# Reordering the per-batch tail of the tensor, scalar and vector streams: key-value transposes, third hidden slice with the normaliser matmuls, kvT evacuation, and rank bookkeeping

A Trainium2 kernel in raw Bass, reviewed for correctness before it was run.

## The reference

~~~python
import numpy as np
import jax
import jax.numpy as jnp
def _softmax(x, axis=-1):
    return jax.nn.softmax(x, axis=axis)
def _gelu(x):
    return jax.nn.gelu(x, approximate=True)
def _silu(x):
    return jax.nn.silu(x)
def _sigmoid(x):
    return jax.nn.sigmoid(x)
def _layernorm(x, axis=-1, eps=1e-05):
    m = jnp.mean(x, axis=axis, keepdims=True)
    v = jnp.var(x, axis=axis, keepdims=True)
    return (x - m) / jnp.sqrt(v + eps)
def _scatter_add(tgt, idx, src, axis=0):
    return tgt.at[idx].add(src)
def _segment_sum(src, seg, n):
    return jax.ops.segment_sum(src, seg, n)
kernel_name = 'mk_prb_d1_jaxref_r4_58ec1c'
def setup_inputs(seed: int=0):
    np.random.seed(seed)
    _w = jnp.asarray
    def _L0_attn_setup():
        import jax, jax.numpy as jnp
        import numpy as np
        NUM_HEADS = 16
        D_MODEL = 256
        HEAD_DIM = D_MODEL // NUM_HEADS
        EPS = 1e-06
        def _feature_map(x):
            return jax.nn.elu(x) + 1.0
        key = jax.random.key(seed)
        ks = jax.random.split(key, 9)
        B, S, D = (4, 2048, D_MODEL)
        scale = 1.0 / np.sqrt(D)
        inputs_q = jax.random.normal(ks[0], (B, S, D), dtype=jnp.float32)
        Wq = jax.random.normal(ks[1], (D, D), dtype=jnp.float32) * scale
        Wk = jax.random.normal(ks[2], (D, D), dtype=jnp.float32) * scale
        Wv = jax.random.normal(ks[3], (D, D), dtype=jnp.float32) * scale
        Wo = jax.random.normal(ks[4], (D, D), dtype=jnp.float32) * scale
        bq = jnp.zeros((D,), jnp.float32)
        bk = jnp.zeros((D,), jnp.float32)
        bv = jnp.zeros((D,), jnp.float32)
        bo = jnp.zeros((D,), jnp.float32)
        return {'inputs_q': inputs_q, 'Wq': Wq, 'bq': bq, 'Wk': Wk, 'bk': bk, 'Wv': Wv, 'bv': bv, 'Wo': Wo, 'bo': bo}
    _L0_attn_in = _L0_attn_setup()
    def _L0_ffn_setup():
        import jax, jax.numpy as jnp
        import numpy as np
        MODEL_DIM = 256
        HIDDEN = 512
        NUM_GROUPS = 2
        EXPERTS_PER_GP = 4
        NUM_EXPERTS = NUM_GROUPS * EXPERTS_PER_GP
        TOP_K = 2
        B, T = (2, 512)
        def _swiglu(x):
            a, b = jnp.split(x, 2, axis=-1)
            return jax.nn.silu(a) * b
        key = jax.random.key(seed)
        ks = jax.random.split(key, 7)
        s = 0.02
        return {'x': jax.random.normal(ks[0], (B, T, MODEL_DIM), jnp.float32), 'w_in': jax.random.normal(ks[1], (HIDDEN * 2, MODEL_DIM), jnp.float32) * s, 'w_out': jax.random.normal(ks[2], (MODEL_DIM, HIDDEN), jnp.float32) * s, 'w1': jax.random.normal(ks[3], (HIDDEN * 2, MODEL_DIM), jnp.float32) * s, 'w2': jax.random.normal(ks[4], (NUM_EXPERTS, MODEL_DIM, HIDDEN), jnp.float32) * s, 'wg': jax.random.normal(ks[5], (NUM_GROUPS, MODEL_DIM), jnp.float32) * s, 'we': jax.random.normal(ks[6], (NUM_EXPERTS, MODEL_DIM), jnp.float32) * s, 'gb': jnp.zeros((NUM_GROUPS,), jnp.float32), 'eb': jnp.zeros((NUM_EXPERTS,), jnp.float32)}
    _L0_ffn_in = _L0_ffn_setup()
    _d = {'L0_attn_inputs_q': _L0_attn_in['inputs_q'], 'L0_attn_Wq': _L0_attn_in['Wq'], 'L0_attn_bq': _L0_attn_in['bq'], 'L0_attn_Wk': _L0_attn_in['Wk'], 'L0_attn_bk': _L0_attn_in['bk'], 'L0_attn_Wv': _L0_attn_in['Wv'], 'L0_attn_bv': _L0_attn_in['bv'], 'L0_attn_Wo': _L0_attn_in['Wo'], 'L0_attn_bo': _L0_attn_in['bo'], 'L0_ffn_w_in': _L0_ffn_in['w_in'], 'L0_ffn_w_out': _L0_ffn_in['w_out'], 'L0_ffn_w1': _L0_ffn_in['w1'], 'L0_ffn_w2': _L0_ffn_in['w2'], 'L0_ffn_wg': _L0_ffn_in['wg'], 'L0_ffn_we': _L0_ffn_in['we'], 'L0_ffn_gb': _L0_ffn_in['gb'], 'L0_ffn_eb': _L0_ffn_in['eb']}
    _x0 = _d['L0_attn_inputs_q']
    _d['L0_attn_inputs_q'] = jax.random.normal(jax.random.fold_in(jax.random.key(seed), 1), (16, 512, 256), dtype=_x0.dtype)
    del _x0
    return _d
def reference(L0_attn_inputs_q, L0_attn_Wq, L0_attn_bq, L0_attn_Wk, L0_attn_bk, L0_attn_Wv, L0_attn_bv, L0_attn_Wo, L0_attn_bo, L0_ffn_w_in, L0_ffn_w_out, L0_ffn_w1, L0_ffn_w2, L0_ffn_wg, L0_ffn_we, L0_ffn_gb, L0_ffn_eb):
    def _L0_attn_ref(inputs_q, Wq, bq, Wk, bk, Wv, bv, Wo, bo):
        import jax, jax.numpy as jnp
        import numpy as np
        NUM_HEADS = 16
        D_MODEL = 256
        HEAD_DIM = D_MODEL // NUM_HEADS
        EPS = 1e-06
        def _feature_map(x):
            return jax.nn.elu(x) + 1.0
        B, S, D = inputs_q.shape
        H, Dh = (NUM_HEADS, HEAD_DIM)
        q = (inputs_q @ Wq + bq).reshape(B, S, H, Dh)
        k = (inputs_q @ Wk + bk).reshape(B, S, H, Dh)
        v = (inputs_q @ Wv + bv).reshape(B, S, H, Dh)
        q = _feature_map(q)
        k = _feature_map(k)
        kv = jnp.einsum('bkhd,bkhm->bhdm', k, v)
        out = jnp.einsum('bqhd,bhdm->bqhm', q, kv)
        normalizer = jnp.einsum('bqhd,bkhd->bqh', q, k)
        normalizer = jnp.maximum(normalizer, EPS)
        out = out / normalizer[..., None]
        out = out.reshape(B, S, D)
        return out @ Wo + bo
    def _L0_ffn_ref(x, w_in, w_out, w1, w2, wg, we, gb, eb):
        import jax, jax.numpy as jnp
        import numpy as np
        MODEL_DIM = 256
        HIDDEN = 512
        NUM_GROUPS = 2
        EXPERTS_PER_GP = 4
        NUM_EXPERTS = NUM_GROUPS * EXPERTS_PER_GP
        TOP_K = 2
        B, T = (2, 512)
        def _swiglu(x):
            a, b = jnp.split(x, 2, axis=-1)
            return jax.nn.silu(a) * b
        Bs, Ts, C = x.shape
        S = Bs * Ts
        flat = x.reshape(S, C)
        shared = _swiglu(flat @ w_in.T) @ w_out.T
        g_probs = jax.nn.softmax(flat @ wg.T + gb, axis=-1)
        g_idx = jnp.argmax(g_probs, axis=-1)
        e_logits = flat @ we.T + eb
        egid = jnp.arange(NUM_EXPERTS) // EXPERTS_PER_GP
        masked = jnp.where(g_idx[:, None] == egid[None, :], e_logits, -jnp.inf)
        e_probs = jax.nn.softmax(masked, axis=-1)
        g_prob = jnp.take_along_axis(g_probs, g_idx[:, None], axis=1)
        p_expert = e_probs * g_prob
        topv, topi = jax.lax.top_k(p_expert, TOP_K)
        w_se = jnp.zeros((S, NUM_EXPERTS), x.dtype).at[jnp.arange(S)[:, None], topi].add(topv)
        h = _swiglu(flat @ w1.T)
        routed = jnp.zeros_like(shared)
        for e in range(NUM_EXPERTS):
            routed = routed + h * w_se[:, e:e + 1] @ w2[e].T
        return (shared + routed).reshape(Bs, Ts, C)
    x = L0_attn_inputs_q
    xn = _layernorm(x, axis=-1)
    x = x + _L0_attn_ref(xn, L0_attn_Wq, L0_attn_bq, L0_attn_Wk, L0_attn_bk, L0_attn_Wv, L0_attn_bv, L0_attn_Wo, L0_attn_bo) + _L0_ffn_ref(xn, L0_ffn_w_in, L0_ffn_w_out, L0_ffn_w1, L0_ffn_w2, L0_ffn_wg, L0_ffn_we, L0_ffn_gb, L0_ffn_eb)
    return x
_drawn_inputs = setup_inputs
def setup_inputs(seed=0):
    import zlib
    import numpy as np
    out = dict(_drawn_inputs(seed))
    spreads = {'L0_attn_bq': (0.0, 2.0),
     'L0_attn_bk': (0.0, 2.0),
     'L0_attn_bv': (0.0, 0.8),
     'L0_attn_bo': (0.0, 0.8),
     'L0_ffn_gb': (0.0, 0.8),
     'L0_ffn_eb': (0.0, 0.8)}
    factors = {'L0_attn_Wq': 55.32,
     'L0_attn_Wk': 28.52,
     'L0_ffn_w1': 8.0,
     'L0_ffn_w2': 8.0,
     'L0_ffn_wg': 8.0,
     'L0_ffn_we': 8.0,
     'L0_attn_Wv': 8.0,
     'L0_attn_Wo': 5.575,
     'L0_ffn_w_in': 8.0,
     'L0_ffn_w_out': 8.0}
    for name, (base, spread) in spreads.items():
        noise = np.random.default_rng([zlib.crc32(name.encode()), seed]).standard_normal(out[name].shape)
        drawn = base * np.exp(spread * noise) if base else spread * noise
        out[name] = jnp.asarray(drawn.astype(out[name].dtype))
    for name, factor in factors.items():
        out[name] = (out[name] * factor).astype(out[name].dtype)
    return out
~~~

## The kernel before

This version passed the check below.

Parts that the change does not touch are left out, as marked.

~~~python
import numpy as np
import concourse.bass as bass
from concourse import mybir
from contextlib import ExitStack
def layer_program(nc, x, w_k, w_v, w_q, w_o, w_in, w_out, w_exp, w_rt, b_q, b_v, b_k, b_o, b_rt,
                  c_ident, c_tri, c_head, c_heads, c_spread, c_row, c_before, c_part, out):
    f32, f32r, bf16, i32 = mybir.dt.float32, mybir.dt.float32r, mybir.dt.bfloat16, mybir.dt.int32
    ALU = mybir.AluOpType
    ACT = mybir.ActivationFunctionType
    AX = mybir.AxisListType.X
    P = 128
    B, S, D = 16, 512, 256
    N = B * S
    TB = S // P
    DC = D // P
    HC = 4
    E = 8
    NCLS = 12
    NSLOT = 32
    NT = 76
    NG = NT // TB
    SENT = NCLS * N
    ROWS = SENT + P
    UNIT = (2 * 1024 + E * HC * D) // B
    EPS_LN, EPS_N = 1e-5, 1e-6
    xn_d = nc.dram_tensor("xn_d", (N + P, D), f32, kind="Internal").ap()
    base_d = nc.dram_tensor("base_d", (N + P, D), f32, kind="Internal").ap()
    tab_d = nc.dram_tensor("tab_d", (ROWS, 4), i32, kind="Internal").ap()
    ctx = ExitStack()
    with ctx:
        def sb(name, shape, dt):
            return ctx.enter_context(nc.sbuf_tensor(name, shape, dt))
        def sem(name):
            return ctx.enter_context(nc.semaphore(name))
        def pair(name, shape):
            return sb(name + "_hi", shape, f32r), sb(name + "_lo", shape, f32r)
        KL = D + 10
        wkv_hi, wkv_lo = pair("wkv", [P, DC, KL + D])
        wq_hi, wq_lo = pair("wq", [P, DC, D])
        win_hi, win_lo = pair("win", [P, DC, 1024])
        wout_hi, wout_lo = pair("wout", [P, HC, D])
        wexp_hi, wexp_lo = pair("wexp", [P, B * UNIT])
# ... lines 43 to 68 left out
        NROW = 16 + 3 * NSLOT
# ... lines 70 to 125 left out
        bank = [ctx.enter_context(nc.psum_tensor(f"bank{i}", [P, 512], f32)) for i in range(8)]
# ... lines 127 to 143 left out
        q_done = sem("q_done")
        hid_done = sem("hid_done")
        acc_done = sem("acc_done")
        rt_done = sem("rt_done")
# ... lines 148 to 154 left out
        ek_rdy = sem("ek_rdy")
        eq_rdy = sem("eq_rdy")
        ex_rdy = sem("ex_rdy")
        neg_rdy = sem("neg_rdy")
# ... lines 159 to 164 left out
        tlo = sem("tlo")
        kb_rdy = sem("kb_rdy")
        phik_rdy = sem("phik_rdy")
        phiq_rdy = sem("phiq_rdy")
        lg_rdy = sem("lg_rdy")
        oh_rdy = sem("oh_rdy")
        gate_rdy = sem("gate_rdy")
        kvm_rdy = sem("kvm_rdy")
        var_rdy = sem("var_rdy")
# ... lines 174 to 208 left out
        def wait(e, s, n):
            if not isinstance(n, int) or n > 0:
                e.wait_ge(s, n)
        def wait_apart(e, s, n):
            wait(e, s, n)
            if not isinstance(n, int):
                e.sem_inc(passed, 1)
        def rounds(e, body, n):
# ... lines 217 to 224 left out
        stage = [
# ... lines 226 to 228 left out
            (by_chunk(expt[:, 0, :], D), w_q, wq_hi[:, :, :], wq_lo[:, :, :]),
            (flat(phik), w_in[:, 0, :], win_hi[:, 0, :], win_lo[:, 0, :]),
            (flat(phiq), w_in[:, 1, :], win_hi[:, 1, :], win_lo[:, 1, :]),
            (by_chunk(flat(gated), D), w_out, wout_hi[:, :, :], wout_lo[:, :, :]),
        ]
# ... lines 234 to 243 left out
        def _(sp):
# ... lines 245 to 256 left out
            sp.dma_start(base_d[N:N + P, :], zero_rows).then_inc(fill_st, 16)
            def load_store(b, last):
                wait(sp, wexp_split, b)
                sp.dma_start(wstage[:, :], w_exp[:, bass.ds(b * UNIT, UNIT)]).then_inc(w_ld, 16)
                if not last:
                    sp.wait_ge(res_rdy, b + 1)
                    sp.wait_ge(xn_rdy, b + 1)
# ... lines 264 to 289 left out
        def _(pe):
            def transposes(banks, done, free_sem, free_of, ready, ready_n):
                pe.wait_ge(ready, ready_n)
                for c in range(DC):
                    wait(pe, free_sem[c], free_of[c])
                    for t in range(TB):
                        mm = pe.transpose(bank[banks[c]][:, t * P:(t + 1) * P], xn[:, t, c * P:(c + 1) * P], ident[:, :])
                    mm.then_inc(done, 1)
            def normaliser(k):
                t, c = k // DC, k % DC
                return pe.matmul(bank[6][:, 16 * t:16 * t + 16], phiq[:, c, t * P:(t + 1) * P], khead[:, c, :],
                                 start=(c == 0), stop=(c == DC - 1))
            def hidden(j, banks, frees, w_hi, w_lo, done, beside=None):
                for half in range(2):
                    if half == 0:
                        wait(pe, frees[0][0], frees[0][1])
                    else:
                        wait(pe, frees[1][0], frees[1][1])
                    lo = half * 512 + j * P
                    for c in range(DC):
                        mm = mm3(pe, bank[banks[half]][:, :], w_hi[:, c, lo:lo + P], w_lo[:, c, lo:lo + P],
                                 xnT_hi[:, c, :], xnT_lo[:, c, :], c == 0, c == DC - 1)
                        if beside is not None:
                            for k in range(2):
                                small = beside(4 * half + 2 * c + k)
                if beside is not None:
                    small.then_inc(nb_done, 1)
                mm.then_inc(done, 1)
            def batch(b, last):
                for t in range(TB):
                    if t == 0:
                        pe.wait_ge(tlo, DC * (b + 1))
                        wait(pe, sil_rdy, HC * b)
                    elif t == 1:
                        wait(pe, gate_rdy, HC * b)
                    x_hi, x_lo = xnT_hi[:, :, t * P:(t + 1) * P], xnT_lo[:, :, t * P:(t + 1) * P]
                    for c in range(DC):
                        mm = mm3(pe, bank[t][:, 0:KL], x_hi[:, c, :], x_lo[:, c, :],
                                 wkv_hi[:, c, 0:KL], wkv_lo[:, c, 0:KL], c == 0, c == DC - 1)
                    mm.then_inc(k_done, 1)
                    if t == 0:
                        wait(pe, qn_rdy, DC * b)
                    elif t == 2:
                        pe.wait_ge(kb_rdy, TB * b + 1)
                    for c in range(DC):
                        mm = mm3(pe, bank[7 if t < 2 else 0][:, (t % 2) * D:(t % 2 + 1) * D], x_hi[:, c, :], x_lo[:, c, :],
                                 wkv_hi[:, c, KL:KL + D], wkv_lo[:, c, KL:KL + D], t % 2 == 0 and c == 0, c == DC - 1, True)
                    if t % 2 == 1:
                        mm.then_inc(v_done, 1)
                for o in range(DC):
                    if o == 0:
                        wait(pe, mlo_rdy, b)
                    else:
                        wait(pe, base_rdy, DC * b - 1)
                    for c in range(DC):
                        mm = mm3(pe, bank[4 + o][:, :], wq_hi[:, c, o * P:(o + 1) * P], wq_lo[:, c, o * P:(o + 1) * P],
                                 xnT_hi[:, c, :], xnT_lo[:, c, :], c == 0, c == DC - 1)
                    mm.then_inc(q_done, 1)
                hidden(0, (6, 7), ((base_rdy, DC * b), (v_rdy, 2 * b + 1)), win_hi, win_lo, hid_done)
                pe.wait_ge(phik_rdy, 2 * (b + 1))
                pe.wait_ge(v_rdy, 2 * (b + 1))
                for c in range(DC):
                    for t in range(TB):
                        mm = pe.matmul(bank[2][:, c * (P + 1):(c + 1) * (P + 1)], phik[:, t, c * P:(c + 1) * P], v[:, t, c, :],
                                       start=(c == 0 and t == 0), stop=(t == TB - 1), skip_group_check=True)
                mm.then_inc(acc_done, 1)
                hidden(1, (0, 1), ((v_rdy, 2 * (b + 1)), (kb_rdy, TB * b + 2)), win_hi, win_lo, hid_done)
                pe.wait_ge(kvm_rdy, b + 1)
                pe.wait_ge(eq_rdy, DC * (b + 1))
                for c in range(DC):
                    mm = pe.transpose(bank[5][:, c * P:(c + 1) * P], kvm[:, c, :], ident[:, :])
                mm.then_inc(kvt_done, 1)
                pe.wait_ge(phiq_rdy, DC * (b + 1))
                pe.wait_ge(gate_rdy, HC * b + 1)
                hidden(2, (3, 4), ((kb_rdy, TB * (b + 1)), (eq_rdy, DC * b + 1)), win_hi, win_lo, hid_done, normaliser)
                hidden(3, (0, 1), ((sil_rdy, HC * b + 2), (gate_rdy, HC * b + 2)), win_hi, win_lo, hid_done)
                pe.wait_ge(rn_rdy, b + 1)
                for t in range(TB):
                    mm = pe.transpose(bank[7][0:32, t * P:(t + 1) * P], rn[:, t, :], ident[:, :])
                mm.then_inc(nb_done, 1)
                pe.wait_ge(oh_rdy, b + 1)
                pe.wait_ge(kvT_rdy, b + 1)
                W = NSLOT
                pe.matmul(bank[5][:, 256:256 + TB * W], triones[:, 0, :], oh[:, :, :].rearrange("p t c -> p (t c)"),
                          start=True, stop=False, skip_group_check=True)
                for n in range(TB, 0, -1):
                    o = 256 + (TB + 1 - n) * W
                    mm = pe.matmul(bank[5][:, o:o + n * W], triones[:, 1, :], oh[:, 0:n, :].rearrange("p t c -> p (t c)"),
                                   start=False, stop=(n == 1), skip_group_check=True)
                mm.then_inc(rt_done, 1)
                pe.wait_ge(gate_rdy, HC * b + 3)
                for c in range(DC):
                    mm = pe.matmul(bank[4][:, c * D:(c + 1) * D], kvT[:, c, :], wo[:, c, :], start=True, stop=True)
                mm.then_inc(m_done, 1)
                if not last:
                    transposes((2, 3), t_done, (kvm_rdy, sil_rdy), (b + 1, HC * b + 3), xn_rdy, b + 2)
                else:
                    pe.wait_ge(info_rdy, 1)
                    for n in range(3):
                        mm = pe.matmul(bank[2][0:1, n * NT:(n + 1) * NT], info[0:NT, n:n + 1], ident[0:NT, 0:NT],
                                       start=True, stop=True)
                    mm.then_inc(info_done, 1)
                pe.wait_ge(rhi_rdy, b + 1)
                for c in range(DC):
                    mm = pe.matmul(bank[6 + c][:, :], spread[:, c, :], rsplit, start=True, stop=True)
                    mm.then_inc(nb_done, 1)
                def y(t):
                    return bank[5 + t // 2][:, (t % 2) * D:(t % 2 + 1) * D]
                pe.wait_ge(rank_rd, b + 1)
                pe.wait_ge(hlo_rdy, HC * b + 3)
                for t in range(TB):
                    if t == 2:
                        pe.wait_ge(qn_rdy, DC * b + 1)
                    for j in range(HC - 1):
                        mm3(pe, y(t), h_hi[:, j, t * P:(t + 1) * P], h_lo[:, j, t * P:(t + 1) * P],
                            wout_hi[:, j, :], wout_lo[:, j, :], t % 2 == 0 and j == 0, False, True)
                pe.wait_ge(mlo_rdy, b + 1)
                pe.wait_ge(qlo_rdy, DC * (b + 1))
                for t in range(TB):
                    for c in range(DC):
                        mm3(pe, y(t), qn_hi[:, c, t * P:(t + 1) * P], qn_lo[:, c, t * P:(t + 1) * P],
                            m_hi[:, c, :], m_lo[:, c, :], False, False, True)
                pe.wait_ge(hlo_rdy, HC * (b + 1))
                for t in range(TB):
                    mm = mm3(pe, y(t), h_hi[:, 3, t * P:(t + 1) * P], h_lo[:, 3, t * P:(t + 1) * P],
                             wout_hi[:, 3, :], wout_lo[:, 3, :], False, True, True)
                    if t % 2 == 1:
                        mm.then_inc(y_done, 1)
            pe.wait_ge(const_set, 3)
            pe.wait_ge(setup_ld, 16 * (13 + len(stage)))
            transposes((2, 3), t_done, (t_done, t_done), (0, 0), xn_rdy, 1)
            pe.wait_ge(w_split, 1)
            rounds(pe, batch, B)
            w1_hi = wexp_hi[:, 0:2048].rearrange("p (c n) -> p c n", c=DC)
            w1_lo = wexp_lo[:, 0:2048].rearrange("p (c n) -> p c n", c=DC)
            pe.wait_ge(wexp_split, B)
            pe.wait_ge(infoi_rdy, 1)
            pe.wait_ge(tlo, DC * B)
            transposes((1, 2), st_done, (gate_rdy, infoi_rdy), (HC * B, 1), xs_ld, 16 * TB)
            def group(g, last):
                pe.wait_ge(stlo, DC * (g + 1))
                def experts(t):
                    return [pe.value_load(info_i[0:1, n, bass.ds(g * TB + t, 1)], min_val=0, max_val=(E - 1) * HC * D)
                            for n in range(2)]
                hidden(0, (0, 1), ((sgate, HC * g), (stlo, DC * g + 1)), w1_hi, w1_lo, shid_done)
                at = [experts(0)]
                hidden(1, (2, 3), ((stlo, DC * (g + 1)), (ysum, TB * g - 3)), w1_hi, w1_lo, shid_done)
                at.append(experts(1))
                if isinstance(g, int) and g == 0:
                    pe.wait_ge(base_rdy, DC * B)
                hidden(2, (4, 5), ((ysum, TB * g - 2), (ysum, TB * g - 1)), w1_hi, w1_lo, shid_done)
                at.append(experts(2))
                hidden(3, (6, 0), ((ysum, TB * g), (ssil, HC * g + 1)), w1_hi, w1_lo, shid_done)
                at.append(experts(3))
                if not last:
                    transposes((1, 2), st_done, (sgate, ssil), (HC * g + 1, HC * g + 2), xs_ld, 16 * TB * (g + 2))
                free = ((sgate, HC * g + 2), (ssil, HC * g + 3), (sgate, HC * g + 3), (ssil, HC * g + 4))
                def second(t, js, start, stop):
                    for n in range(2):
                        for j in js:
                            off = at[t][n] + (2048 + j * D)
                            r_hi = wexp_hi[:, bass.ds(off, D)]
                            r_lo = wexp_lo[:, bass.ds(off, D)]
                            mm = mm3(pe, bank[3 + t][:, n * D:(n + 1) * D], h_hi[:, j, t * P:(t + 1) * P],
                                     h_lo[:, j, t * P:(t + 1) * P], r_hi, r_lo, start and n == 0 and j == 0, stop, True)
                    return mm
                pe.wait_ge(shlo, HC * g + 3)
                for t in range(TB):
                    pe.wait_ge(*free[t])
                    second(t, range(HC - 1), True, False)
                pe.wait_ge(shlo, HC * (g + 1))
                for t in range(TB):
                    second(t, (HC - 1,), False, True).then_inc(sw_done, 1)
            rounds(pe, group, NG)
        @block.scalar
        def _(act):
            act.wait_ge(setup_ld, 16 * (13 + len(stage)))
            for buf, _, hi, _ in stage:
                act.copy(hi, buf).then_inc(w_round, 1)
            def t_high(b):
                for c in range(DC):
                    act.wait_ge(t_done, DC * b + c + 1)
                    wait(act, hid_done, HC * b)
                    act.copy(xnT_hi[:, c, :], bank[2 + c][:, :]).then_inc(thi, 1)
            def silu(j, n, hid, gate_bank, lo_prev, sil, first_wait=None):
                act.wait_ge(hid, n + 1)
                wait(act, lo_prev, n - 1)
                act.activation(gated[:, j % 2, :], bank[gate_bank][:, :], ACT.Silu).then_inc(sil, 1)
            def high(j, n, gate, hhi):
                act.wait_ge(gate, n + 1)
                act.copy(h_hi[:, j, :], gated[:, j % 2, :]).then_inc(hhi, 1)
            def batch(b, last):
                for i in range(2):
                    act.wait_ge(v_done, 2 * b + i + 1)
                    wait(act, acc_done, b)
                    act.copy(v[:, 2 * i:2 * i + 2, :, 0:P],
                             bank[7 if i == 0 else 0][:, :].rearrange("p (t c n) -> p t c n", t=2, c=DC)).then_inc(v_rdy, 1)
                    act.wait_ge(kb_rdy, TB * b + 2 * i + 2)
                    wait(act, phiq_rdy, DC * (b - 1) + i + 1)
                    src = kb[:, 2 * i:2 * i + 2, :].rearrange("p t n -> p (t n)")
                    act.activation(expt[:, i, :], src, ACT.Relu, scale=-1.0).then_inc(neg_rdy, 1)
                    act.wait_ge(neg_rdy, 4 * b + i + 1)
                    act.activation(expt[:, i, :], expt[:, i, :], ACT.Exp, scale=-1.0).then_inc(ek_rdy, 1)
                for o in range(DC):
                    act.wait_ge(q_done, DC * b + o + 1)
                    act.wait_ge(phik_rdy, 2 * b + o + 1)
                    act.activation(expt[:, o, :], bank[4 + o][:, :], ACT.Relu, bias=nbq[:, o:o + 1], scale=-1.0).then_inc(neg_rdy, 1)
                    act.activation(relut[:, o, :], bank[4 + o][:, :], ACT.Relu, bias=bq[:, o:o + 1])
                    act.wait_ge(neg_rdy, 4 * b + o + 3)
                    act.activation(expt[:, o, :], expt[:, o, :], ACT.Exp, scale=-1.0).then_inc(eq_rdy, 1)
                act.wait_ge(lg_rdy, b + 1)
                act.activation(ex[:, :, :], lg[:, :, :], ACT.Exp).then_inc(ex_rdy, 1)
                wait(act, y_done, DC * b)
                gates = (6, 0, 3, 0)
                for j in range(HC):
                    silu(j, HC * b + j, hid_done, gates[j], hlo_rdy, sil_rdy)
                    if j == 3:
                        act.wait_ge(nb_done, 4 * b + 2)
                        act.copy(rsplit, bank[7][0:32, :]).then_inc(rhi_rdy, 1)
                        act.wait_ge(m_done, b + 1)
                        act.copy(m_hi[:, :, :].rearrange("p c n -> p (c n)"), bank[4][:, :]).then_inc(mhi_rdy, 1)
                    high(j, HC * b + j, gate_rdy, hhi_rdy)
                    if j == 1:
                        act.wait_ge(kvt_done, b + 1)
                        act.copy(kvT[:, :, :].rearrange("p c n -> p (c n)"), bank[5][:, 0:DC * P]).then_inc(kvT_rdy, 1)
                if not last:
                    t_high(b + 1)
                for c in range(DC):
                    act.wait_ge(qn_rdy, DC * b + c + 1)
                    act.copy(qn_hi[:, c, :], qn[:, c, :]).then_inc(qhi_rdy, 1)
            t_high(0)
            act.wait_ge(fill_st, 16 * (NCLS + 3))
            rounds(act, batch, B)
            def st_high(g):
                for c in range(DC):
                    act.wait_ge(st_done, DC * g + c + 1)
                    wait(act, shid_done, HC * g)
                    act.copy(xnT_hi[:, c, :], bank[1 + c][:, :]).then_inc(sthi, 1)
            def group(g, last):
                gates = (0, 2, 4, 6)
                wait(act, sw_done, TB * g)
                for j in range(HC):
                    silu(j, HC * g + j, shid_done, gates[j], shlo, ssil)
                    high(j, HC * g + j, sgate, shhi)
                if not last:
                    st_high(g + 1)
            act.wait_ge(hid_done, HC * B)
            act.wait_ge(y_done, DC * B)
            act.wait_ge(hlo_rdy, HC * B)
            st_high(0)
            rounds(act, group, NG)
        @block.vector
        def _(dve):
            LN_LINKS, RT_LINKS, RK_LINKS = 2, 25, 3
            PER = LN_LINKS + RT_LINKS + RK_LINKS
            state = [0, 0]
            def start(n):
                state[:] = n, 0
            def link(ins):
                ins.then_inc(v_link, 1)
                state[1] += 1
                dve.wait_ge(v_link, state[0] + state[1])
            def norm(b):
                dve.wait_ge(x_ld, 16 * (b + 1))
                for t in range(TB):
                    ins = dve.bn_stats(stats[:, t, :], xt[:, t, :])
                link(ins)
                if not isinstance(b, int):
                    dve.sem_inc(passed, 1)
                for t in range(TB):
                    ins = dve.bn_aggr(mv[:, t, :], stats[:, t, :])
                link(ins)
                dve.tensor_scalar(var[:, :], mv[:, :, 1], EPS_LN, None, ALU.add).then_inc(var_rdy, 1)
            def normalise(b):
                dve.wait_ge(rstd_rdy, b + 1)
                wait(dve, xn_st, 16 * b)
                wait(dve, t_done, DC * b)
                for t in range(TB):
                    ins = dve.tensor_scalar(xn[:, t, :], xt[:, t, :], mv[:, t, 0:1], rstd[:, t:t + 1], ALU.subtract, ALU.mult)
                ins.then_inc(xn_rdy, 1)
            def t_low(b):
                for c in range(DC):
                    dve.wait_ge(thi, DC * b + c + 1)
                    dve.tensor_tensor(xnT_lo[:, c, :], bank[2 + c][:, :], xnT_hi[:, c, :].bitcast(f32), ALU.subtract).then_inc(tlo, 1)
            def logits_in(b):
                dve.wait_ge(kb_rdy, TB * (b + 1))
                link(dve.tensor_tensor(lmax[:, :, 0], lg[:, :, 0], lg[:, :, 1], ALU.max))
                link(dve.tensor_reduce(lmax[:, :, 1:3], lg[:, :, 2:10].rearrange("p t (g e) -> p t g e", g=2), AX, ALU.max))
# ... lines 578 to 620 left out
            def ranks_in(b):
                dve.wait_ge(rt_done, b + 1)
                dve.tensor_tensor(rank[:, :, :], rank_bank, run[:, :].unsqueeze(1).broadcast_to([P, TB + 1, NSLOT]),
                                  ALU.add).then_inc(rank_rd, 1)
            def ranks(b):
                dve.wait_ge(rank_rd, b + 1)
                link(dve.tensor_copy(run[:, :], rank[:, TB, :]))
# ... lines 628 to 632 left out
                dve.tensor_tensor(gated[:, j % 2, :], gated[:, j % 2, :], bank[up_bank][:, :], ALU.mult).then_inc(out_sem, 1)
            def batch(b, last):
                start(LN_LINKS + PER * b)
                def k_in(t):
                    dve.wait_ge(k_done, TB * b + t + 1)
                    dve.tensor_tensor(kb[:, t, :], bank[t][:, 0:D], bk[:, :], ALU.add)
                    dve.tensor_tensor(lg[:, t, :], bank[t][:, D:KL], brt[:, :], ALU.add).then_inc(kb_rdy, 1)
                def phi_k(i):
                    dve.wait_ge(ek_rdy, 2 * b + i + 1)
                    wait(dve, acc_done, b)
                    dve.scalar_tensor_tensor(phik[:, 2 * i:2 * i + 2, :].rearrange("p t n -> p (t n)"),
                                             kb[:, 2 * i:2 * i + 2, :].rearrange("p t n -> p (t n)"), 0.0,
                                             expt[:, i, :], ALU.max, ALU.add).then_inc(phik_rdy, 1)
                for t in range(TB):
                    k_in(t)
                phi_k(0)
                logits_in(b)
                phi_k(1)
                for o in range(DC):
                    dve.wait_ge(eq_rdy, DC * b + o + 1)
                    wait(dve, nb_done, 4 * (b - 1) + 1)
                    dve.tensor_tensor(phiq[:, o, :], expt[:, o, :], relut[:, o, :], ALU.add).then_inc(phiq_rdy, 1)
                probabilities(b)
                gate(0, HC * b, hid_done, 7, sil_rdy, gate_rdy)
                acc = bank[2][:, 0:DC * (P + 1)].rearrange("p (c n) -> p c n", c=DC)
                dve.wait_ge(acc_done, b + 1)
                dve.tensor_copy(ksum[:, :], acc[:, :, P]).then_inc(kstep, 1)
                dve.wait_ge(kstep, 5 * b + 1)
                for c in range(DC):
                    dve.tensor_scalar(khead[:, c, :], heads[:, c, :], ksum[:, c:c + 1], None, ALU.mult)
                for c in range(DC):
                    ins = dve.scalar_tensor_tensor(kvm[:, c, :], bv[:, c, :], ksum[:, c:c + 1], acc[:, c, 0:P],
                                                   ALU.mult, ALU.add)
                ins.then_inc(kstep, 1)
                dve.wait_ge(kstep, 5 * b + 2)
                dve.tensor_tensor(kvm[:, :, :], kvm[:, :, :], head[:, :].unsqueeze(1).broadcast_to([P, DC, P]),
                                  ALU.mult).then_inc(kvm_rdy, 1)
                wait(dve, rt_done, b)
                best_two(b)
                gate(1, HC * b + 1, hid_done, 1, sil_rdy, gate_rdy)
                if not last:
                    norm(b + 1)
                dve.wait_ge(nb_done, 4 * b + 1)
                whole, high_part = rn[:, :, 16:32], rn[:, :, 0:16]
                dve.tensor_scalar(whole, bank[6][:, 0:64].rearrange("p (t h) -> p t h", t=TB), EPS_N, None, ALU.max).then_inc(kstep, 1)
                dve.wait_ge(kstep, 5 * b + 3)
                dve.reciprocal(whole, whole).then_inc(kstep, 1)
                dve.wait_ge(kstep, 5 * b + 4)
                dve.tensor_copy(high_part.bitcast(f32r), whole).then_inc(kstep, 1)
                dve.wait_ge(kstep, 5 * b + 5)
                dve.tensor_tensor(whole, whole, high_part, ALU.subtract).then_inc(rn_rdy, 1)
                gate(2, HC * b + 2, hid_done, 4, sil_rdy, gate_rdy)
                if not last:
                    normalise(b + 1)
                table_rows(b)
                ranks_in(b)
                if last:
                    ranks(b)
                    tile_list()
                dve.wait_ge(mhi_rdy, b + 1)
                mflat = "p c n -> p (c n)"
                dve.tensor_tensor(m_lo[:, :, :].rearrange(mflat), bank[4][:, :], m_hi[:, :, :].rearrange(mflat).bitcast(f32),
                                  ALU.subtract).then_inc(mlo_rdy, 1)
                gate(3, HC * b + 3, hid_done, 1, sil_rdy, gate_rdy)
                if not last:
                    ranks(b)
                for c in range(DC):
                    dve.wait_ge(nb_done, 4 * b + 3 + c)
                    dve.tensor_tensor(qn[:, c, :], phiq[:, c, :], bank[6 + c][:, :], ALU.mult).then_inc(qn_rdy, 1)
                for c in range(DC):
                    dve.wait_ge(qhi_rdy, DC * b + c + 1)
                    dve.tensor_tensor(qn_lo[:, c, :], qn[:, c, :], qn_hi[:, c, :].bitcast(f32), ALU.subtract).then_inc(qlo_rdy, 1)
                if not last:
                    t_low(b + 1)
                else:
                    dve.wait_ge(info_done, 1)
                    dve.tensor_copy(info_i[:, :, :].rearrange("p n t -> p (n t)"), bank[2][0:1, 0:3 * NT]).then_inc(infoi_rdy, 1)
                dve.wait_ge(res_rdy, b + 1)
                for n in range(2):
                    dve.wait_ge(y_done, DC * b + n + 1)
                    part_ = res[:, 2 * n:2 * n + 2, :].rearrange("p t d -> p (t d)")
                    dve.tensor_tensor(part_, part_, bank[5 + n][:, :], ALU.add).then_inc(base_rdy, 1)
            def tile_list():
                dve.wait_ge(x_ld, 16 * (B + 1))
                dve.wait_ge(v_link, LN_LINKS + PER * (B - 1) + RT_LINKS + RK_LINKS)
                def step(ins, k):
                    ins.then_inc(t_link, 1)
                    dve.wait_ge(t_link, k)
                step(dve.tensor_tensor(cnt[:, :], run[:, :], slot_row, ALU.subtract), 1)
                step(dve.tensor_scalar(cnt[:, :], cnt[:, :], float(P - 1), None, ALU.add), 2)
                step(dve.tensor_copy(cnt_i[:, :], cnt[:, :]), 3)
                step(dve.tensor_single_scalar(cnt_i[:, :], cnt_i[:, :], 7, ALU.arith_shift_right), 4)
                step(dve.tensor_copy(cnt[:, :], cnt_i[:, :]), 5)
                big = kb[:, :, :].rearrange("p t n -> p (t n)").rearrange("p (a c) -> p a c", a=NSLOT)
                step(dve.tensor_tensor(big, before,
                                       cnt[:, :].unsqueeze(1).broadcast_to([P, NSLOT, NSLOT]), ALU.mult), 6)
                step(dve.tensor_reduce(first[:, :], big, AX, ALU.add), 7)
                step(dve.tensor_tensor(cnt[:, :], cnt[:, :], first[:, :], ALU.add), 8)
                step(dve.tensor_scalar(memb[:, :], first[:, :], part, None, ALU.is_le), 9)
                step(dve.tensor_scalar(cnt[:, :], cnt[:, :], part, None, ALU.is_gt), 10)
                step(dve.tensor_tensor(memb[:, :], memb[:, :], cnt[:, :], ALU.mult), 11)
                step(dve.tensor_tensor(memt[:, 0, :], memb[:, :], slot_ea, ALU.mult), 12)
                step(dve.tensor_tensor(memt[:, 1, :], memb[:, :], slot_eb, ALU.mult), 13)
                step(dve.tensor_scalar(first[:, :], first[:, :], -float(P), part128, ALU.mult, ALU.add), 14)
                step(dve.tensor_tensor(first[:, :], first[:, :], slot_row, ALU.add), 15)
                step(dve.tensor_scalar(first[:, :], first[:, :], -float(SENT), None, ALU.add), 16)
                step(dve.tensor_tensor(memt[:, 2, :], memb[:, :], first[:, :], ALU.mult), 17)
                step(dve.tensor_reduce(info[:, 0:3], memt, AX, ALU.add), 18)
                dve.tensor_scalar(info[:, 2:3], info[:, 2:3], float(SENT), None, ALU.add).then_inc(info_rdy, 1)
            dve.wait_ge(setup_ld, 16 * (13 + len(stage)))
            dve.tensor_scalar(nbq[:, :], bq[:, :], -1.0, None, ALU.mult)
            dve.memset(triones[:, 1, :], 1.0)
            dve.memset(v[:, :, :, P:P + 1], 1.0)
            dve.tensor_copy(triones[:, 0, :], tri_f)
            dve.tensor_copy(spread[:, :, :], spread_f)
            dve.tensor_copy(run[:, :], slot_row)
            dve.tensor_copy(tok[:, :], tok0).then_inc(const_set, 1)
            dve.wait_ge(const_set, 3)
            start(0)
            norm(0)
            normalise(0)
            for n, (buf, _, hi, lo) in enumerate(stage):
                dve.wait_ge(w_round, n + 1)
                ins = dve.tensor_tensor(lo, buf, hi.bitcast(f32), ALU.subtract)
                if n == 3:
                    dve.wait_ge(thi, DC)
                    t_low(0)
            ins.then_inc(w_split, 1)
            rounds(dve, batch, B)
            def st_low(g):
                for c in range(DC):
                    dve.wait_ge(sthi, DC * g + c + 1)
                    dve.tensor_tensor(xnT_lo[:, c, :], bank[1 + c][:, :], xnT_hi[:, c, :].bitcast(f32), ALU.subtract).then_inc(stlo, 1)
            def group(g, last):
                ups = (1, 3, 5, 0)
                for j in range(HC):
                    gate(j, HC * g + j, shid_done, ups[j], ssil, sgate)
                    dve.wait_ge(shhi, HC * g + j + 1)
                    dve.tensor_tensor(h_lo[:, j, :], gated[:, j % 2, :], h_hi[:, j, :].bitcast(f32), ALU.subtract).then_inc(shlo, 1)
                if not last:
                    st_low(g + 1)
                dve.wait_ge(bs_ld, 16 * TB * (g + 1))
# ... lines 775 to 787 left out
        def _(pool):
# ... lines 789 to 797 left out
            def low(j, n, hhi, hlo):
                pool.wait_ge(hhi, n + 1)
                pool.tensor_tensor(h_lo[:, j, :], gated[:, j % 2, :], h_hi[:, j, :].bitcast(f32), ALU.subtract).then_inc(hlo, 1)
            def batch(b, last):
                wait(pool, base_st, 16 * b)
                pool.wait_ge(x_ld, 16 * (b + 1))
# ... lines 804 to 806 left out
                low(1, HC * b + 1, hhi_rdy, hlo_rdy)
                if not last:
                    reciprocal_root(b + 1)
                low(2, HC * b + 2, hhi_rdy, hlo_rdy)
# ... lines 811 to 848 left out
            pool.wait_ge(base_st, 16 * B)
            def group(g, last):
                if not last:
                    tokens(g + 1)
                if not isinstance(g, int) or g:
                    scatter(g - 1)
                bases(g)
# ... lines 856 to 858 left out
def constants():
    P, D, N = 128, 256, 8192
# ... lines 861 to 882 left out
def kernel(**inputs):
# ... lines 884 to 912 left out
    args = [nc.dram_tensor(k, v.shape, mybir.dt.from_np(v.dtype), kind="ExternalInput").ap() for k, v in arrays.items()]
    args.append(nc.dram_tensor("out", (8192, 256), mybir.dt.float32, kind="ExternalOutput").ap())
# ... lines 915 to 918 left out
~~~

## The change

The change fills waiting time in each batch. The tensor engine now runs the third hidden slice, with the normaliser matmuls threaded through it, before it transposes the masked key-value product, so it need not stall for `kvm` first. The scalar engine evacuates the transposed product one gate later to match. The vector engine produces `qn` before the rank bookkeeping, so the output matmuls that need `qn` can start earlier.

~~~diff
--- before.py
+++ after.py
@@ -353,16 +353,16 @@
                         mm = pe.matmul(bank[2][:, c * (P + 1):(c + 1) * (P + 1)], phik[:, t, c * P:(c + 1) * P], v[:, t, c, :],
                                        start=(c == 0 and t == 0), stop=(t == TB - 1), skip_group_check=True)
                 mm.then_inc(acc_done, 1)
                 hidden(1, (0, 1), ((v_rdy, 2 * (b + 1)), (kb_rdy, TB * b + 2)), win_hi, win_lo, hid_done)
-                pe.wait_ge(kvm_rdy, b + 1)
-                pe.wait_ge(eq_rdy, DC * (b + 1))
-                for c in range(DC):
-                    mm = pe.transpose(bank[5][:, c * P:(c + 1) * P], kvm[:, c, :], ident[:, :])
-                mm.then_inc(kvt_done, 1)
                 pe.wait_ge(phiq_rdy, DC * (b + 1))
                 pe.wait_ge(gate_rdy, HC * b + 1)
                 hidden(2, (3, 4), ((kb_rdy, TB * (b + 1)), (eq_rdy, DC * b + 1)), win_hi, win_lo, hid_done, normaliser)
+                pe.wait_ge(kvm_rdy, b + 1)
+                pe.wait_ge(eq_rdy, DC * (b + 1))
+                for c in range(DC):
+                    mm = pe.transpose(bank[5][:, c * P:(c + 1) * P], kvm[:, c, :], ident[:, :])
+                mm.then_inc(kvt_done, 1)
                 hidden(3, (0, 1), ((sil_rdy, HC * b + 2), (gate_rdy, HC * b + 2)), win_hi, win_lo, hid_done)
                 pe.wait_ge(rn_rdy, b + 1)
                 for t in range(TB):
                     mm = pe.transpose(bank[7][0:32, t * P:(t + 1) * P], rn[:, t, :], ident[:, :])
@@ -508,9 +508,9 @@
                         act.copy(rsplit, bank[7][0:32, :]).then_inc(rhi_rdy, 1)
                         act.wait_ge(m_done, b + 1)
                         act.copy(m_hi[:, :, :].rearrange("p c n -> p (c n)"), bank[4][:, :]).then_inc(mhi_rdy, 1)
                     high(j, HC * b + j, gate_rdy, hhi_rdy)
-                    if j == 1:
+                    if j == 2:
                         act.wait_ge(kvt_done, b + 1)
                         act.copy(kvT[:, :, :].rearrange("p c n -> p (c n)"), bank[5][:, 0:DC * P]).then_inc(kvT_rdy, 1)
                 if not last:
                     t_high(b + 1)
@@ -693,13 +693,13 @@
                 mflat = "p c n -> p (c n)"
                 dve.tensor_tensor(m_lo[:, :, :].rearrange(mflat), bank[4][:, :], m_hi[:, :, :].rearrange(mflat).bitcast(f32),
                                   ALU.subtract).then_inc(mlo_rdy, 1)
                 gate(3, HC * b + 3, hid_done, 1, sil_rdy, gate_rdy)
-                if not last:
-                    ranks(b)
                 for c in range(DC):
                     dve.wait_ge(nb_done, 4 * b + 3 + c)
                     dve.tensor_tensor(qn[:, c, :], phiq[:, c, :], bank[6 + c][:, :], ALU.mult).then_inc(qn_rdy, 1)
+                if not last:
+                    ranks(b)
                 for c in range(DC):
                     dve.wait_ge(qhi_rdy, DC * b + c + 1)
                     dve.tensor_tensor(qn_lo[:, c, :], qn[:, c, :], qn_hi[:, c, :].bitcast(f32), ALU.subtract).then_inc(qlo_rdy, 1)
                 if not last:
~~~

## The check

The check is the build for the chip, then a run in the instruction-level simulator with its race detector on. The run must end, and the outputs must be finite and agree with the reference within bounds. The ways it can end:

A. it passes
B. a data race: two accesses to the same memory (SBUF, PSUM or DRAM) that nothing orders, a PSUM bank conflict among them
C. a semaphore race: a wait that different increments can meet, or an increment or clear that is not ordered with a wait and can change what the wait sees
D. deadlock or hang: instructions wait on each other for ever, whether the build finds the cycle, the simulator stops, or the run times out
E. NaN or inf turns up in an output or on the way
F. wrong values: finite, but they differ from the reference by more than the check allows
G. a read of memory that was never written or still holds another tile's data, or an access out of bounds
H. the build refuses the kernel: no space, an operand or instruction that the hardware rules do not allow, or a check of the builder such as low-precision accumulation
I. the chip stops the program with an error

## The review, before the run

**Normaliser operands (least trusted).** `hidden(2, ..., normaliser)` issues `pe.matmul(bank[6][:, 16 * t:16 * t + 16], phiq[:, c, ...], khead[:, c, :], ...)`.
- `phiq` is covered by `pe.wait_ge(phiq_rdy, DC * (b + 1))`.
- `khead` is written on the vector engine by `dve.tensor_scalar(khead[:, c, :], heads[:, c, :], ksum[:, c:c + 1], None, ALU.mult)`, which carries no increment. It is published only by later instructions: the `kvm` step on `kstep`, then `kvm_rdy`.
- The old code waited `kvm_rdy >= b + 1` before `hidden(2)`, and that also covered `khead`. The wait now sits after `hidden(2)`.

The nearest waits left ahead of the normalisers in trip b=0 are these:
- `phiq_rdy >= 2`: incremented before `probabilities(b)`, so before `khead`.
- `gate_rdy >= 1`: incremented by `gate(0, ...)`, which precedes `dve.wait_ge(acc_done, b + 1)`, the `ksum` copy and both `khead` writes.
- `kb_rdy >= 4` and, before the second half, `eq_rdy >= 1`: both earlier still.
- `hidden(1)` waited `v_rdy >= 2` and `kb_rdy >= 2`, also earlier.

No path runs from the `khead` write to the matmul read. The second half adds only the `eq_rdy` wait, so all eight normaliser matmuls are exposed. The same holds in every trip.

**Timing of that pair.** Both engines are released at about the same moment, the end of `gate(0)`. The tensor engine first runs one `mm3` of 512 columns. The vector engine runs a two-column copy, a `kstep` wait and two 16-column multiplies. The data may well arrive in time, so values can be right by luck. A detector that goes by ordering still reports it. If the read came first, trip 0 would meet unwritten memory and later trips the previous batch's `khead`.

**`khead` the other way.** Next trip's write follows `dve.wait_ge(nb_done, 4 * b + 1)` in vector order, so write-after-read is safe.

**`kvm` and bank 5.** The moved transposes keep `kvm_rdy >= b + 1` and `eq_rdy >= DC * (b + 1)`. The query readers of bank 5 have therefore finished and `kvm` is complete. The next `kvm` write follows `acc_done`, which is later in tensor order. Safe.

**`kvT`.** The copy at `j == 2` waits `kvt_done >= b + 1`, one increment per trip as before. The tensor engine waits `kvT_rdy` before the rank matmuls reuse bank 5 and before the `kvT` matmuls. Safe.

**Deadlock.** `high(2)` needs gate 2, which needs `rn_rdy`, which needs `nb_done >= 4b + 1` from `hidden(2)`. None of these needs `kvT`. `hidden(3)` needs only the first two silus and gates. No cycle.

**Banks 3, 4, 6 and 2.** Banks 3 and 4 keep their frees. Bank 6's gate half is read by `silu(0)`, and `gate_rdy >= HC*b + 1` implies that read is done. Bank 2 is rewritten by the transposes only after `kvm_rdy`, so `acc` stays intact.

**`ranks(b)` after `qn`.** `rank_rd` is incremented in `ranks_in`, which did not move. No `link` call lies in the `qn` loop, so the order and totals of `v_link` (2 + 25 + 3 per trip) are unchanged. `qn` waits `nb_done` 4b+3 and 4b+4, which depend on `rhi_rdy` and not on `ranks`. The last trip still calls `ranks` before `tile_list`. Safe.

**Counts and numerics.** `nb_done` still gets 1 + 1 + 2 = 4 per trip, in the same order. `hid_done` and `kvt_done` counts are unchanged. No shape, dtype or arithmetic changes.

The one open suspicion is not closed by any line: the read of `khead` on the tensor engine lost its ordering against the vector write.

Chances: A 4%, B 88%, C 1%, D 1%, E 2%, F 1%, G 3%, H 0%, I 0%.
Forecast: B.

## The result

The version failed with a data race.

~~~text
RaceCondition: Single-core race (core 0)
WRITE(khead) without proper synchronization with prior op READ(khead) which is PE instruction #104, but this WRITE is only synchronized with PE instructions through #88.
Prior Instruction I-450 :  PE Matmult out=[dt.float32@bank6_set:[[512, 128], [1, 16]]] in=[dt.float32@khead_set:[[32, 128], [1, 16]], dt.float32@phiq_set:[[1024, 128], [1, 128]]] start_tensor_calc=True stop_tensor_calc=False tile_size=(128, 128) tile_position=(0, 0) 
Current Instruction I-3145 : DVE TensorScalarPtr wait:S[kstep]>=1 out=[dt.float32@khead_set:[[32, 128], [1, 16]]] in=[dt.float32@heads_set:[[32, 128], [1, 16]], dt.float32@ksum_set:[[2, 128], [1, 1]]] op0=AluOpType.mult reverse0=False op1=AluOpType.bypass reverse1=False apply_transpose=False is_tensor_scalar_addr=False is_scalar_tensor_tensor=False is_tensor_tensor_scan=False negate_second_output=False 
~~~

## The repair

A later version passed the same check. Against the failing version:

~~~diff
--- before.py
+++ after.py
@@ -349,18 +349,19 @@
                 pe.wait_ge(phik_rdy, 2 * (b + 1))
                 pe.wait_ge(v_rdy, 2 * (b + 1))
                 for c in range(DC):
                     for t in range(TB):
                         mm = pe.matmul(bank[2][:, c * (P + 1):(c + 1) * (P + 1)], phik[:, t, c * P:(c + 1) * P], v[:, t, c, :],
                                        start=(c == 0 and t == 0), stop=(t == TB - 1), skip_group_check=True)
                 mm.then_inc(acc_done, 1)
                 hidden(1, (0, 1), ((v_rdy, 2 * (b + 1)), (kb_rdy, TB * b + 2)), win_hi, win_lo, hid_done)
                 pe.wait_ge(phiq_rdy, DC * (b + 1))
+                pe.wait_ge(kstep, 5 * b + 2)
                 pe.wait_ge(gate_rdy, HC * b + 1)
                 hidden(2, (3, 4), ((kb_rdy, TB * (b + 1)), (eq_rdy, DC * b + 1)), win_hi, win_lo, hid_done, normaliser)
                 pe.wait_ge(kvm_rdy, b + 1)
                 pe.wait_ge(eq_rdy, DC * (b + 1))
                 for c in range(DC):
                     mm = pe.transpose(bank[5][:, c * P:(c + 1) * P], kvm[:, c, :], ident[:, :])
                 mm.then_inc(kvt_done, 1)
                 hidden(3, (0, 1), ((sil_rdy, HC * b + 2), (gate_rdy, HC * b + 2)), win_hi, win_lo, hid_done)
                 pe.wait_ge(rn_rdy, b + 1)
~~~

## Why

**The fault.** `normaliser` reads two buffers in `pe.matmul(bank[6][:, 16 * t:16 * t + 16], phiq[:, c, t * P:(t + 1) * P], khead[:, c, :],`. The vector engine writes `khead` in `dve.tensor_scalar(khead[:, c, :], heads[:, c, :], ksum[:, c:c + 1], None, ALU.mult)`, which increments nothing. Those writes become known to other engines only through later vector instructions, first the `kstep` increment on the last `kvm` product and then `kvm_rdy`.

In the passing version `pe.wait_ge(kvm_rdy, b + 1)` stood before `hidden(2, ...)`. It stood by the transposes of `kvm`, yet it also ordered `khead` before the normaliser. The change moved it behind `hidden(2, ...)`. The waits left in front are `phiq_rdy`, `gate_rdy >= HC * b + 1`, `kb_rdy` and, before the second half of `hidden(2, ...)`, `eq_rdy`. All of them are met by work that comes before the `khead` writes: in vector order `gate(0, ...)` precedes `dve.wait_ge(acc_done, b + 1)`, the `ksum` copy and the `khead` writes.

**The message.** The write carries `wait:S[kstep]>=1`. The code waits `5 * b + 1` there, so this is trip 0 and the first of its two `khead` writes.

The instruction numbers can be counted, taking `mm3` (its body is left out) as three matmuls:
- First transposes: 8.
- Key and value products, 4 × 12: up to 56.
- Queries, 12: up to 68.
- `hidden(0)`, 12: up to 80.
- The eight `acc` matmuls: up to 88. The last of these increments `acc_done`.
- `hidden(1)`, 12: up to 100.
- The first `mm3` of `hidden(2)`: up to 103.
- The first normaliser: 104.

Number 88 is thus exactly what `dve.wait_ge(acc_done, b + 1)` gives the vector engine. Number 104 is the normaliser with `k = 0`, so `t = 0` and `c = 0`, which fits `start_tensor_calc=True stop_tensor_calc=False`. That both numbers come out supports the size taken for `mm3`.

The tool calls the read the prior operation and the write the current one. The report therefore has the shape of a write after a read, although the program means the write to come first. It is the pair within one trip. The next trip's write is held by `dve.wait_ge(nb_done, 4 * b + 1)`.

**The repair.** One line, `pe.wait_ge(kstep, 5 * b + 2)`, stands before `hidden(2, ...)`. `kstep` rises five times per batch. The second rise is on the last `kvm` product, which follows both `khead` writes in the vector stream. The value before the trip is `5 * b`, and the third rise waits for `nb_done` from this same `hidden(2)`, so the wait is met at exactly `5 * b + 2`. In the printed lines, everything that rise needs from the tensor engine lies earlier in the tensor stream, so no cycle shows, and the repaired version passed.

The line restores the lost order, so it cures the fault. It asks for one vector instruction less than the old `kvm_rdy` wait, because the mask multiply is not needed by the normaliser. The moved transposes, the `j == 2` evacuation and the moved `ranks(b)` stay as they were in the repaired version, which passed. They are not the cause.

**Not settled.** The run stopped at the race, so whether the early read would have put NaN or wrong values into the output is not run. Some lines are left out, so an earlier write to `khead` cannot be fully excluded. Later trips are not shown either; the code has the same gap there.

## On a chip

The fault could do harm on a chip: the Trainium skill, page "Trainium Architecture — The Big Picture", says that engines run in parallel and synchronise only through semaphores, and that unsynchronised access to the same memory is a real hazard. A normaliser matmul that runs early would take whatever `khead` holds, by the code the previous batch's values from the second trip on, and give wrong denominators, and nothing in the printed code would flag it. How often it would lose the race on silicon is shown by nothing here.

## The review in hindsight

The review was right. The deciding step was to list both operands of the moved matmul, see that the `khead` write "carries no increment", and check every remaining wait against the place of that write in the vector stream.

One guess was left unconfirmed. It held that "The data may well arrive in time, so values can be right by luck", from both engines being released by `gate(0)`. The tool lists the matmul read as the prior operation and the `khead` write as the later one, which does not support the guess but does not show the timing on a chip either. The review did name that order as the alternative, and the forecast did not rest on the guess.

The paragraph "`khead` the other way" is correct about the next trip. The report looks like a write after a read, but it is the trip 0 pair, not the pair cleared there.

## What to carry to other kernels

When a wait is moved past work on the same engine, list every operand of the instructions it used to precede, not only the buffer it is named after. A semaphore incremented by a later compute instruction, as on the vector engine here, can also cover earlier writes of that engine that increment nothing, and a reader may depend on that silently. A later DMA's increment or one on a trailing nop does not by itself give such cover. Restore an order from the write to the reader, here a wait on the first vector instruction after the write that increments a semaphore, and run the check again. A detector may report such a lost order as a write after a read, so check whether the pair lies in one trip or across two.
